# A change to a kernel

A Trainium2 kernel in raw Bass. Each change is traced through the code before it is run; then its result is given, and at the end why.

## The inputs

From the reference program:

~~~python
kernel_name = 'mk_gnn_preln_d4_gnn_r8_5c631a'
~~~

The reference program's inputs, by name, type and shape:

~~~text
x: float32 [12500, 64]
src: int32 [200000]
dst: int32 [200000]
edge_attr_64: float32 [200000, 64]
edge_weight: float32 [200000]
edge_weight_n2: float32 [200000]
L0_gnn_msg_W1: float32 [192, 64]
L0_gnn_msg_b1: float32 [64]
L0_gnn_msg_W2: float32 [64, 64]
L0_gnn_msg_b2: float32 [64]
L0_gnn_upd_W1: float32 [128, 64]
L0_gnn_upd_b1: float32 [64]
L0_gnn_upd_W2: float32 [64, 64]
L0_gnn_upd_b2: float32 [64]
L1_gnn_W: float32 [64, 64]
L1_gnn_b: float32 [64]
L1_gnn_deg_coeff: float32 [2]
L1_gnn_coeff_param: float32 [3]
L1_gnn_scale_param: float32 [1]
L2_gnn_W1_l: float32 [64, 64]
L2_gnn_b1_l: float32 [64]
L2_gnn_W1_r: float32 [64, 64]
L2_gnn_W2_l: float32 [64, 64]
L2_gnn_b2_l: float32 [64]
L2_gnn_W2_r: float32 [64, 64]
L3_gnn_attn_w: float32 [128, 1]
L3_gnn_lin_w: float32 [64, 128]
L3_gnn_lin_b: float32 [64]
~~~

## The kernel

This version passes the check below. Parts that the changes do not touch are left out, as marked.

~~~python
from contextlib import ExitStack
import concourse.bass as bass
from concourse import mybir
P = 128
D = 64
TPC = 8
CE = P * TPC
U = 8
LEAD = 4
HOTS = 4
KEPT = 2
KRING = 6
EARLY = (2, 3)
GT = 10
XG = 42
NEG = -1.0e30
BIG = 1.0e30
TOP = 96
SB = 256
TG = 30
GE = P * TG
KF = 5
PC = 7
JP = TG // 2
# ... lines 25 to 30 stand in the diff
AX = mybir.AxisListType.X
class Step:
    def __init__(self, sem):
        self.sem, self.before = sem, 0
    def at(self, g):
        return self.before + g + 1
def gnn_kernel(nc, a, out):
    N, E = a["x"].shape[0], a["src"].shape[0]
    def loop(eng, start, end):
        return nc.Fori(start, end, engines=bass.OrderedEngineSet([eng.engine]), hint_back_edge=True)
    C = -(-E // CE)
    NG = -(-(N + P) // (2 * P * GT)) * 2
    NT = NG * GT
    NPAD = NT * P
    FULL, TAIL = N // P, N % P
    HALF = C // 2
    TWICE = C * CE - E
    assert C % 2 == 0 and C * KEPT % TPC == 0 and HALF <= P and TWICE % TPC == 0 and TAIL and E >= CE and (C - 1) * CE < E
    DUP = TWICE // TPC
    NGR = -(-E // GE)
    NSB = -(-N // SB)
    TWICE_G = NGR * GE - E
    assert NGR % 2 and NSB % 2 and NSB // 2 == 24 and E >= GE
    with ExitStack() as ctx:
        def sb(name, shape, dt=F32):
            return ctx.enter_context(nc.sbuf_tensor(name, shape, dt))
        def sem(name):
            return ctx.enter_context(nc.semaphore(name))
        def dram(name, shape, dt=F32):
            return nc.dram_tensor(name, shape, dt, kind="Internal").ap()
        msg_src = dram("msg_src", (NPAD, D))
# ... lines 62 to 67 stand in the diff
        iota_kept = dram("iota_kept", (1, JP * (NSB + P) * 2), BF16)
        rec_f = dram("rec_f", (NGR, P, TG))
        srow = dram("srow", (NGR, NSB * P), BF16)
        dcol = dram("dcol", (NGR, P, NSB))
        pair_rows = dram("pair_rows", (NSB, 2, NGR * P), BF16)
        bcol = dram("bcol", (P, NGR * NSB))
        soft = dram("soft", (NPAD, D + 2))
        QUADS = C * KEPT // TPC
        kept_rows = dram("kept_rows", (C, P, KEPT * D))
        soft_dst = dram("soft_dst", (NPAD, 1))
        X = sb("X", [P, NT, D])
        acc = sb("acc", [P, NPAD])
        keep = sb("keep", [P, NT * D])
# ... lines 81 to 86 stand in the diff
        lower = sb("lower", [P, P])
        trash = sb("trash", [P, 1])
        small = sb("small", [P, 32])
        gbase = sb("gbase", [P, NGR])
        gbase0 = sb("gbase0", [P, NGR])
        gbase_i = sb("gbase_i", [1, NGR], I32)
        gstate = sb("gstate", [P, 16])
        cmax = sb("cmax", [P, NSB])
# ... lines 95 to 104 left out
        iota_p1 = sb("iota_p1", [P, 2])
# ... lines 106 to 121 left out
        rdeg = sb("rdeg", [P, NT])
        ps = ctx.enter_context(nc.psum_tensor("ps", [P, 8, 512], F32))
        edge_cols = ExitStack()
        dstf = edge_cols.enter_context(nc.sbuf_tensor("dstf", [P, C, TPC], F32))
        srci = edge_cols.enter_context(nc.sbuf_tensor("srci", [P, C, TPC], I32))
        s_held = sem("held")
        def hold(eng):
            eng.sem_inc(s_held, 1)
        def bc(v, shape):
            return v.broadcast_to(shape)
        ld = sem("loads")
        loads, index_loads = [], []
        ld_index, ld_weights, ld_groups, records_saved = sem("index_loads"), sem("weight_loads"), sem("group_loads"), sem("records_saved")
        def col(v):
            return v.rearrange("(a b) -> a b", b=1)
        def row(v):
# ... lines 138 to 140 left out
        s_z = sem("zeroed")
        with nc.Block() as block:
# ... lines 143 to 180 left out
            s_i = sem("iotas")
            @block.gpsimd
            def _(pool):
                pool.memset(ident[:], 0.0).then_inc(s_i, 1)
# ... lines 185 to 197 left out
                pool.iota(iota_p1[:], [[P, 2]], base=1, channel_multiplier=1, allow_small_or_imprecise_dtypes=True).then_inc(s_i, 1)
# ... lines 199 to 206 left out
            def _(dve):
                dve.memset(X[:, FULL:NT, :], 0.0).then_inc(s_z, 1)
# ... lines 209 to 220 left out
                dve.tensor_copy(ident_b[:], ident[:]).then_inc(s_z, 1)
# ... lines 222 to 225 left out
        s_ones = sem("ones_row")
        out_sem = [[sem(f"rows_out{k}_{s}") for s in range(2)] for k in range(2)]
# ... lines 228 to 250 left out
        def phase(name, take, plan, rows, early=None, counting=None):
            with ExitStack() as scratch:
                used = []
                def pair(n, shape):
                    return [scratch.enter_context(nc.sbuf_tensor(f"{name}_{n}{k}", shape, F32)) for k in range(2)]
# ... lines 256 to 264 left out
                def done(ins, step):
                    if step not in steps:
                        steps[step] = Step(sem("node_" + step))
                    if step not in used:
                        used.append(step)
                    ins.then_inc(steps[step].sem, 1)
                def after(eng, step, g, back=0):
                    if step not in steps:
                        steps[step] = Step(sem("node_" + step))
                    if not (isinstance(g, int) and g < back):
                        eng.wait_ge(steps[step].sem, steps[step].at(g - back))
# ... lines 276 to 278 left out
                def store(k):
                    table, buf, cols, step, _ = rows[k]
                    def f(sp, g, s, turn):
                        after(sp, step, g)
                        hold(sp)
                        with nc.allow_non_contiguous_dma("a column of scores"):
                            sp.dma_start(node_rows(table, g), group_of(T, g)[:, :, 0:cols] if buf == "T" else src_of[buf][s][:, :, 0:cols]).then_inc(out_sem[k][s], 16)
# ... lines 286 to 308 left out
                    done(dve.tensor_tensor(tN[s][:], tN[s][:], group_of(keepN, g), ALU.add), "pre")
# ... lines 310 to 329 left out
                    done(dve.tensor_tensor(tN[s][:], tN[s][:], group_of(keepN, g), ALU.add), "pre")
# ... lines 331 to 530 left out
                if take in ("prop", "sage1", "sage2"):
                    @block.gpsimd
                    def _(pool):
                        for g in range(NG):
                            nodes = slice(g * (GT * P), (g + 1) * (GT * P))
                            if take != "prop":
                                after(pool, "sums", g)
                            done(pool.memset(acc[0:TOP, nodes], 0.0), "zeroed")
                            if take == "sage2":
                                done(pool.memset(acc[TOP:TOP + 1, nodes], NEG), "no_max")
# ... lines 541 to 545 left out
        s_acc0 = sem("acc_zeroed")
        gathered = [sem(f"gathered{k}") for k in range(U)]
        stored = [sem(f"kept_stored{k}") for k in range(KRING)]
        s_const, n_const = sem("constant_columns"), [0]
        s_next = sem("next_bases")
        n_next = [0]
        def zero_records():
            half = REC0 + 3300
            with nc.Block() as block:
                @block.vector
                def _(dve):
                    dve.memset(acc[:, REC0:half], 0.0).then_inc(s_acc0, 1)
                @block.gpsimd
                def _(pool):
                    pool.memset(acc[:, half:REC1], 0.0).then_inc(s_acc0, 1)
                    pool.memset(acc[:, DST0:DST1], 0.0).then_inc(s_acc0, 1)
        def move_bases(dve, to_start):
            if to_start:
                dve.tensor_copy(base_bc[:], base0[:]).then_inc(s_next, 1)
            else:
# ... lines 566 to 574 stand in the diff
                kept_in = [scope.enter_context(nc.semaphore(f"{name}_kept{h}")) for h in range(U if kept else 0)]
                FETCHED = TPC - kept
                def buf(n, shape, dt=F32, k=2):
                    return [scope.enter_context(nc.sbuf_tensor(f"{name}_{n}{i}", shape, dt)) for i in range(k)]
                B = {"G": buf("G", [P, TPC, cols], k=U), "idx": buf("idx", [P, TPC], I32, k=U),
                     "OH": buf("OH", [P, TPC, P], k=HOTS), "drel": buf("drel", [P, TPC])}
                if win_table is not None:
# ... lines 582 to 590 stand in the diff
                        if "msg" in B:
                            for m in B["msg"]:
                                dve.memset(m[:, :, D:D + 1], 1.0).then_inc(s_const, 1)
                            n_const[0] += len(B["msg"])
                            dve.wait_ge(s_const, n_const[0])
                        move_bases(dve, True)
                rounds = nc.values_load(rounds_i[0:1, 0:1], min_val=1, max_val=NT)
                with nc.Fori(0, rounds) as r:
                    def at(c, back=0):
                        return c + (1 + U - back)
                    def chunks(eng, *stages):
                        def iteration(i, k, hi):
                            for lag, body in stages:
                                s = k - lag
                                if s < hi and not (isinstance(i, int) and i * U + s < 0):
                                    body((i * U) + s, s % U, i + (s // U + 1), isinstance(i, int) and i * U + s == C - 1)
                        for k in range(U):
                            iteration(0, k, U)
                        with loop(eng, 1, C // U) as i:
                            for k in range(U):
                                iteration(i, k, U)
                        for k in range(C % U + max(lag for lag, _ in stages)):
                            iteration(C // U, k, C % U)
                    def wait_gather(eng, h, turn):
                        if kept:
                            eng.wait_ge(kept_in[h], turn * 16)
                        eng.wait_ge(gathered[h], turn * (16 * FETCHED))
                    def wait_loads(eng, h, turn):
                        eng.wait_ge(loaded[h % 2], turn * (U // 2 * load_inc) + (h // 2 + 1 - U // 2) * load_inc)
                    K = dict(S=S, B=B, at=at, rows_user=rows_user, oh_user=oh_user, wait_gather=wait_gather, wait_loads=wait_loads, chunks=chunks)
                    def run(eng, key):
                        chunks(eng, *[(lag, lambda c, h, turn, last, f=f: f(K, eng, c, h, turn)) for lag, f in programs[key]])
                    def gather(eng, c, h, turn):
                        eng.wait_ge(S[rows_user], at(c, U))
                        eng.wait_ge(S["idx"], at(c))
                        hold(eng)
                        for j in range(FETCHED):
                            if j % 2 == 0 and paces[j // 2]:
                                user, back = paces[j // 2]
                                if not (isinstance(c, int) and at(c, back) <= 0):
                                    eng.wait_ge(S[user], at(c, back))
                                    hold(eng)
                            gather_tile(eng, h, j)
                    def gather_tile(eng, h, j):
                        eng.indirect_dma_start(B["G"][h][:, j, :], None, src_table, bass.IndirectOffsetOnAxis(
                            ap=B["idx"][h][:, j:j + 1], axis=0)).then_inc(gathered[h], 16)
                    with nc.Block() as block:
                        if load_inc:
                            @block.sync
                            def _(sp):
                                def body(c, h, turn, last):
                                    b = h % 2
                                    if win_table is not None:
                                        first = sp.value_load(base_i[0:1, bass.ds(c, 1)], min_val=0, max_val=N)
                                        sp.wait_ge(S[win_user], at(c, 2))
                                        hold(sp)
                                        with nc.allow_non_contiguous_dma("a window's column"):
                                            sp.dma_start(B["win"][b][:], win_table[bass.ds(first, P), 0:wcols]).then_inc(loaded[b], 16)
                                    if edges:
                                        sp.wait_ge(S["edge_turned"], at(c, 2))
                                        hold(sp)
# ... lines 652 to 657 stand in the diff
                                    sp.dma_start(B["G"][h][:, FETCHED:TPC, :].rearrange("p j d -> p (j d)"), kept_rows[bass.ds(c, 1)].rearrange("o p n -> p (o n)")).then_inc(kept_in[h], 16)
                                chunks(sp, *([(0, load_kept)] if kept else []), (2, body))
                        @block.gpsimd
                        def _(eng):
                            chunks(eng, (0, lambda c, h, turn, last: gather(eng, c, h, turn)))
                        @block.vector
                        def _(dve):
                            for s in S.values():
                                dve.sem_inc(s, U)
                            run(dve, "dve")
                            dve.wait_ge(S[last_stage], at(C - 1))
# ... lines 669 to 675 left out
                    with nc.Block() as block:
                        @block.gpsimd
                        def _(eng):
                            landed = [(C // U + (k < C % U)) * (16 * FETCHED) for k in range(U)]
# ... lines 680 to 683 left out
                        def _(sp):
                            for s in [*S.values(), *loaded, *kept_in, s_held]:
# ... lines 686 to 688 left out
        def wide(v, m):
            return v.rearrange("p (j o) -> p j o", o=1).broadcast_to([P, TPC, m])
        iota_all = iota_f[:].rearrange("p (o n) -> p o n", o=1).broadcast_to([P, TPC, P])
        banks = lambda b: ps[:, b:b + 2, :].rearrange("p b q -> p (b q)").rearrange("p (j n) -> p j n", n=P)
        def one_hot(K, dve, c, h, turn):
            S, B, at, b = K["S"], K["B"], K["at"], h % 2
            dve.tensor_scalar(B["drel"][b][:], cols_of(dstf, c), base_bc[:, bass.ds(c, 1)], None, ALU.subtract).then_inc(S["drel"], 1)
            dve.wait_ge(S[K["oh_user"]], at(c, HOTS))
            dve.wait_ge(S["drel"], at(c))
            dve.tensor_tensor(B["OH"][h % HOTS][:], iota_all, wide(B["drel"][b][:], P), ALU.is_equal).then_inc(S["oh"], 1)
        def copy_indices(K, act, c, h, turn):
            S, B, at = K["S"], K["B"], K["at"]
            act.wait_ge(S[K["rows_user"]], at(c, U))
            hold(act)
            act.activation(B["idx"][h][:], cols_of(srci, c), ACT.Copy).then_inc(S["idx"], 1)
        def turn_one_hot(K, pe, c, h, turn):
            S, B, at, b = K["S"], K["B"], K["at"], h % 2
            pe.wait_ge(S["oh"], at(c))
            pe.wait_ge(S["oht"], at(c, 1))
# ... lines 708 to 718 stand in the diff
            for j in range(TPC):
                ins = pe.matmul(ps[0:m, 6 + h % 2, 0:P], rows(j), B["OH"][h % HOTS][:, j, :], start=(j == 0), stop=(j == TPC - 1))
            ins.then_inc(S["sums"], 1)
        def add_sums(K, dve, m, c, h):
            S, at = K["S"], K["at"]
            first = dve.value_load(base_i[0:1, bass.ds(c, 1)], min_val=0, max_val=N)
            dve.wait_ge(S["sums"], at(c))
            dve.wait_ge(S["acc"], at(c, 1))
            w = acc[0:m, bass.ds(first, P)]
            dve.tensor_tensor(w, w, ps[0:m, 6 + h % 2, 0:P], ALU.add).then_inc(S["acc"], 1)
# ... lines 729 to 736 stand in the diff
            dve.wait_ge(S["wp_rest"], at(c))
            dve.tensor_copy(mid, B["wrest"][b][:]).then_inc(S["wp_mid"], 1)
            dve.wait_ge(S["wp_mid"], at(c))
            dve.tensor_tensor(lo, B["wrest"][b][:], mid, ALU.subtract).then_inc(S["wp_lo"], 1)
        def msg_dve(K, dve, c, h, turn):
            S, B, at, b = K["S"], K["B"], K["at"], h % 2
            dve.wait_ge(S["pre"], at(c))
            dve.wait_ge(S["sums"], at(c, 2))
            K["wait_gather"](dve, h, turn)
            dve.tensor_tensor(B["msg"][b][:, :, 0:D], ps[:, 4 + b, :].rearrange("p (j d) -> p j d", d=D), B["G"][h][:], ALU.add).then_inc(S["summed"], 1)
# ... lines 747 to 755 stand in the diff
            act.wait_ge(S["summed"], at(c))
# ... lines 757 to 763 stand in the diff
            for q in range(TPC // 2):
                ins = pe.transpose(banks(2)[:, q, :], B["edge"][b][:, 2 * q:2 * q + 2, :].rearrange("p j d -> p (j d)"), ident[:])
            ins.then_inc(S["edge_turned"], 1)
        def msg_pe(K, pe, c, h, turn):
            S, B, at, b = K["S"], K["B"], K["at"], h % 2
            pe.wait_ge(S["edgeT"], at(c))
            pe.wait_ge(S["oht"], at(c))
            pe.wait_ge(S["wp_lo"], at(c))
            pe.wait_ge(S["summed"], at(c, 2))
            for q in range(TPC // 2):
                pe.matmul(ps[:, 4 + b, 2 * q * D:(2 * q + 2) * D], B["edgeT"][b][:, q, :], w_edge[:], start=True, stop=False)
                for j in (2 * q, 2 * q + 1):
                    for k in range(3):
                        ins = pe.matmul(ps[:, 4 + b, j * D:(j + 1) * D], B["OHT"][b][:, j, :], B["winp"][b][:, k * D:(k + 1) * D],
                                        start=False, stop=(k == 2 and j % 2 == 1))
            ins.then_inc(S["pre"], 1)
        def msg_pe_sum(K, pe, c, h, turn):
            S, B, at, b = K["S"], K["B"], K["at"], h % 2
            pe.wait_ge(S["msg"], at(c))
            sum_by_node(K, pe, lambda j: B["msg"][b][:, j, :], D + 1, c, h)
        def by_group(v, lo, n):
            return v[lo:lo + n * GE].rearrange("(g p j) -> p g j", p=P, j=TG)
        REC0, REC1, KEPT0 = C * TPC, C * TPC + NGR * KF * TG // 2, 4 * C * TPC + 3 * C + NT
        DST0 = KEPT0 + 2 * NGR * TG
        DST1 = DST0 + NGR * TG
        def in_acc(lo, dt=F32):
            return acc[:, lo:lo + NGR * TG].bitcast(dt).rearrange("p (g j) -> p g j", j=TG)
        g_src_i, g_dst_i, g_ew, g_ew2, g_dst = in_acc(REC0, I32), in_acc(REC0 + NGR * TG, I32), in_acc(KEPT0), in_acc(KEPT0 + NGR * TG), in_acc(DST0)
        recs = acc[:, REC0:REC1].bitcast(BF16).rearrange("p (g k j) -> p g k j", k=KF, j=TG)
        kept_G = [acc[:, lo:lo + TPC * D].rearrange("p (j d) -> p j d", d=D) for lo in (REC1, DST1, DST1 + TPC * D, KEPT0, KEPT0 + TPC * D, KEPT0 + 2 * TPC * D)]
        assert REC1 + TPC * D <= 4 * C * TPC and DST1 + 2 * TPC * D <= NPAD
        def store_kept(pool, q):
            pool.wait_ge(gathered[q % KRING], (q // KRING + 1) * (16 * TPC))
            per = TPC // KEPT
            pool.dma_start(kept_rows[q * per:(q + 1) * per].rearrange("c p n -> p c n"), kept_G[q % KRING].rearrange("p (c j) d -> p c (j d)", j=KEPT)).then_inc(stored[q % KRING], 16)
        def gather_kept(pool, lo, hi):
            for q in range(lo, hi):
                if q >= KRING:
                    pool.wait_ge(stored[q % KRING], (q // KRING) * 16)
                for t in range(TPC):
                    c, j = q * (TPC // KEPT) + t // KEPT, TPC - KEPT + t % KEPT
                    pool.indirect_dma_start(kept_G[q % KRING][:, t, :], None, msg_src, bass.IndirectOffsetOnAxis(
# ... lines 806 to 808 left out
        def group_setup():
            with ExitStack() as scope:
                def buf(n, shape, dt=F32):
                    return scope.enter_context(nc.sbuf_tensor("g_" + n, shape, dt))
# ... lines 813 to 816 left out
                made, cut, turned, plus, weighed = (scope.enter_context(nc.semaphore("g_" + n)) for n in ("made", "cut", "turned", "plus", "weighed"))
# ... lines 818 to 899 left out
        def need(eng, sem, value):
            if not (isinstance(value, int) and value <= 0):
                eng.wait_ge(sem, value)
        def clear_beside(pool):
            for lo, hi in ((0, REC0), (REC1 + TPC * D, KEPT0), (KEPT0 + 3 * TPC * D, DST0), (DST1 + 2 * TPC * D, NPAD)):
                pool.memset(acc[:, lo:hi], 0.0).then_inc(s_acc0, 1)
        def finish_kept(pool):
# ... lines 907 to 911 left out
            pool.memset(acc[:, REC1:REC1 + TPC * D], 0.0).then_inc(s_acc0, 1)
            pool.memset(acc[:, DST1:DST1 + 2 * TPC * D], 0.0).then_inc(s_acc0, 1)
            pool.memset(acc[:, KEPT0:KEPT0 + 3 * TPC * D], 0.0).then_inc(s_acc0, 1)
            pool.inc_swdge_sem(gathered[0:KRING], [n * (16 * TPC) for n in count], mode="sub")
        def build_slots(name, groups, depth, final):
            with ExitStack() as scope:
                S = {n: scope.enter_context(nc.semaphore(f"{name}_{n}")) for n in
                     "oh fields tot tots carry cnt most prod rank dlo off inside late slot ohslot routed base ids turned rows".split()}
                iota_in = scope.enter_context(nc.semaphore(f"{name}_iota_in"))
                loaded = [scope.enter_context(nc.semaphore(f"{name}_loaded{k}")) for k in range(depth)]
                left = [scope.enter_context(nc.semaphore(f"{name}_left{k}")) for k in range(depth)]
                def buf(n, shape, dt=F32, k=depth):
                    return [scope.enter_context(nc.sbuf_tensor(f"{name}_{n}{i}", shape, dt)) for i in range(k)]
# ... lines 925 to 929 left out
                oh, carry, totS = buf("oh", [P, JP, NSB, 2], BF16), buf("carry", [TG, JP, NSB, 2], BF16), buf("totS", [TG, NSB, 2], BF16)
# ... lines 931 to 938 left out
                def at(g, back=0):
                    return g + (1 + depth - back)
                def every(eng, *stages):
# ... lines 942 to 958 left out
                def sp_body(sp, g, b, turn):
                    sp.wait_ge(S["fields"], at(g, depth))
                    hold(sp)
                    sp.dma_start(recb[b][:].rearrange("p k j -> p (k j)"), rec_b[bass.ds(g, 1)].rearrange("o p n -> p (o n)")).then_inc(loaded[b], 16)
                    sp.dma_start(recf[b][:], rec_f[bass.ds(g, 1)].rearrange("o p n -> p (o n)")).then_inc(loaded[b], 16)
# ... lines 964 to 972 left out
                def dve_body(dve, g, b, turn):
# ... lines 974 to 978 left out
                    else:
                        field, target = lambda k: recb[b][:, k, :], recf[b][:]
                        dve.wait_ge(loaded[b], (turn + 1) * 32)
                    dve.tensor_tensor(oh[b][:], iota_s[:], over_s(field(0), NSB), ALU.is_equal).then_inc(S["oh"], 1)
# ... lines 983 to 985 left out
                    dve.wait_ge(S["oh"], at(g))
# ... lines 987 to 1008 left out
                    dve.tensor_tensor(ohslot[b][:], iota_slot[:], over_s(slot[b][:], P), ALU.is_equal).then_inc(S["ohslot"], 1)
# ... lines 1010 to 1012 left out
                def act_body(act, g, b, turn):
                    act.wait_ge(S["tot"], at(g))
                    act.wait_ge(S["carry"], at(g, depth))
                    act.activation(totS[b][:], ps[0:TG, 0, 0:NSB].rearrange("p (s o) -> p s o", o=1).broadcast_to([TG, NSB, 2]), ACT.Copy).then_inc(S["tots"], 1)
                def act_store(act, g, b, turn):
# ... lines 1018 to 1020 left out
                    act.activation(ids[b][:], ps[:, 4 + b, 0:2 * NSB], ACT.Copy).then_inc(S["ids"], 1)
                def act_rows(act, g, b, turn):
                    act.wait_ge(S["turned"], at(g))
                    act.wait_ge(left[b], turn * 80 + 80)
                    act.activation(rows[b][:], ps[0:2 * NSB, 6, 0:P // 2].bitcast(BF16), ACT.Copy).then_inc(S["rows"], 1)
                def pe_body(pe, g, b, turn):
                    pe.wait_ge(S["oh"], at(g))
# ... lines 1028 to 1051 left out
                with nc.Block() as block:
                    @block.sync
                    def _(sp):
# ... lines 1055 to 1060 left out
                        else:
                            with nc.allow_non_contiguous_dma("a row for every partition"):
                                sp.dma_start(flat(iota_s[:]), by_block.broadcast_to([P, JP * NSB * 2])).then_inc(iota_in, 16)
                                sp.dma_start(flat(iota_slot[:]), by_slot.broadcast_to([P, JP * P * 2])).then_inc(iota_in, 16)
# ... lines 1065 to 1178 left out
        def att_slots():
            with ExitStack() as scope:
                S = {n: scope.enter_context(nc.semaphore(f"att_{n}")) for n in
                     "block ohT flip0 flip1 ohs0 ohs1 gathered taken prod dot guard recip sim pos neg weight v hi rest mid lo summed red added".split()}
                rows_in = [scope.enter_context(nc.semaphore(f"att_rows_in{k}")) for k in range(4)]
                win_in = [scope.enter_context(nc.semaphore(f"att_win_in{k}")) for k in range(QS)]
                cols_in = scope.enter_context(nc.semaphore("att_cols_in"))
# ... lines 1186 to 1191 left out
                with nc.Fori(0, rounds) as r:
                    with ExitStack() as inner:
                        def buf(n, shape, dt=F32, k=2):
                            return [inner.enter_context(nc.sbuf_tensor(f"att_{n}{i}", shape, dt)) for i in range(k)]
# ... lines 1196 to 1207 left out
                        def sp_load(sp, i, s):
# ... lines 1209 to 1211 left out
                            sp.dma_start(rows[s % 4][:, :, 0:m * P], pair_rows[bass.ds(b, 1), :, q * PC * P:(q * PC + m) * P].broadcast_to([P, 2, m * P])).then_inc(rows_in[s % 4], 16)
# ... lines 1213 to 1216 left out
                        def act_block(act, b, k):
# ... lines 1218 to 1223 left out
                            act.activation(own[k][:, 1, :], base[:, :, one].rearrange("p g o -> p (g o)"), ACT.Copy, scale=coef[:, 11:12]).then_inc(S["block"], 1)
# ... lines 1225 to 1228 left out
                        def act_take(act, i, s):
# ... lines 1230 to 1232 left out
                            act.activation(C_[s % 4][:, 0:m, :], ps[:, 2 + s % 2, 0:m * W65].rearrange("p (c d) -> p c d", d=W65), ACT.Copy).then_inc(S["taken"], 1)
# ... lines 1234 to 1237 left out
                        def act_one_hots(act, i, s):
# ... lines 1239 to 1241 left out
                            act.activation(ohs[s % 4][:, 0:HALVES, :], turned(0, HALVES), ACT.Copy).then_inc(S["ohs0"], 1)
                            if m > HALVES:
                                act.wait_ge(S["flip1"], seconds(b, q) + 1)
                                act.activation(ohs[s % 4][:, HALVES:m, :], turned(1, m - HALVES), ACT.Copy).then_inc(S["ohs1"], 1)
                        def act_hi(act, i, s):
# ... lines 1247 to 1249 left out
                            act.activation(Vp[s % 4][:, 0:m, 0:D], V[s % 4][:, 0:m, :], ACT.Copy).then_inc(S["hi"], 1)
                        def act_mid(act, i, s):
                            b, q, n, m = place(i, s)
                            act.wait_ge(S["rest"], n + 1)
                            act.activation(Vp[s % 4][:, 0:m, D:2 * D], V[s % 4][:, 0:m, :], ACT.Copy).then_inc(S["mid"], 1)
# ... lines 1255 to 1310 left out
                        def dve_add(dve, i, s):
# ... lines 1312 to 1314 left out
                            dve.wait_ge(S["summed"], n + 1)
# ... lines 1316 to 1351 left out
                        def pe_sum(pe, i, s):
# ... lines 1353 to 1362 left out
                            ins.then_inc(S["summed"], 1)
# ... lines 1364 to 1388 left out
        def slot_sums(name):
            with ExitStack() as scope:
                S = {n: scope.enter_context(nc.semaphore(f"{name}_{n}")) for n in "ohT ohd gathered taken summed red turned added coff coh csum cadd".split()}
                chunk_in = gathered[0:2]
                rows_in = [scope.enter_context(nc.semaphore(f"{name}_rows_in{k}")) for k in range(RING)]
                cols_in = [scope.enter_context(nc.semaphore(f"{name}_cols_in{k}")) for k in range(2)]
# ... lines 1395 to 1405 left out
                with nc.Fori(0, rounds) as r:
                    with ExitStack() as inner:
                        def buf(n, shape, dt=F32, k=2):
                            return [inner.enter_context(nc.sbuf_tensor(f"{name}_{n}{i}", shape, dt)) for i in range(k)]
# ... lines 1410 to 1417 left out
                        def sp_load(sp, i, s):
# ... lines 1419 to 1423 left out
                            if q % BATCH == 0:
# ... lines 1425 to 1427 left out
                                sp.dma_start(rows[ring][:, 0:w], srow[bass.ds(g, 1), 2 * q * P:2 * q * P + w].broadcast_to([P, w])).then_inc(rows_in[ring], 16)
# ... lines 1429 to 1443 left out
                        def dve_reduce(dve, i, s):
# ... lines 1445 to 1448 left out
                            dve.wait_ge(S["summed"], n + 1)
# ... lines 1450 to 1467 left out
                        def dve_chunk(dve, i, s):
# ... lines 1469 to 1472 left out
                            dve.tensor_scalar(chunk_off[k][:], chunk_dst[:, bass.ds(n, 1), :].rearrange("p o j -> p (o j)"), base_bc[:, bass.ds(n + (C - XG), 1)], None, ALU.subtract).then_inc(S["coff"], 1)
# ... lines 1474 to 1476 left out
                            dve.tensor_tensor(chunk_oh[k][:], chunk_iota[:], pairs, ALU.is_equal).then_inc(S["coh"], 1)
# ... lines 1478 to 1501 left out
                        def act_take(act, i, s):
# ... lines 1503 to 1505 left out
                            act.activation(G[s % RING][:, 0:m, :], ps[:, s % RING, 0:m * 3 * D].rearrange("p (c n) -> p c n", c=m), ACT.Copy).then_inc(S["taken"], 1)
# ... lines 1507 to 1518 left out
                        def pe_sum(pe, i, s):
# ... lines 1520 to 1528 left out
                            ins.then_inc(S["summed"], 1)
# ... lines 1530 to 1571 left out
        def soft_act_prep(K, act, c, h, turn):
            S, B, at, b = K["S"], K["B"], K["at"], h % 2
            act.wait_ge(S["oh_turned"], at(c))
# ... lines 1575 to 1577 left out
            act.activation(B["OHT"][b][:], banks(0), ACT.Copy).then_inc(S["oht"], 1)
        def soft_act_ratio(K, act, c, h, turn):
            S, B, at, b = K["S"], K["B"], K["at"], h % 2
            act.wait_ge(S["em"], at(c))
            act.activation(B["Q"][b][:, 0:TOP], B["q"][b][:, 7:8].broadcast_to([P, TOP]), ACT.Exp).then_inc(S["ratio"], 1)
# ... lines 1583 to 1586 left out
        def soft_pe_spread(K, pe, c, h, turn):
            S, B, at, b = K["S"], K["B"], K["at"], h % 2
            pe.wait_ge(S["em"], at(c))
            pe.wait_ge(S["oht"], at(c))
# ... lines 1591 to 1603 left out
        def soft_pe_rows(K, pe, c, h, turn):
# ... lines 1605 to 1607 left out
            pe.matmul(ps[0:TOP + 1, 5, b * P:(b + 1) * P], B["Q"][b][:], ident[:], start=True, stop=True).then_inc(S["rows"], 1)
        def soft_pe_sum(K, pe, c, h, turn):
            pe.wait_ge(K["S"]["msg"], K["at"](c))
            sum_by_node(K, pe, lambda j: K["B"]["msg"][h % 2][:, j, :], D + 1, c, h)
        def soft_dve_old(K, dve, c, h, turn):
# ... lines 1613 to 1617 left out
            dve.tensor_copy(B["mrow"][b][:], acc[TOP:TOP + 1, bass.ds(first, P)]).then_inc(S["mrow"], 1)
        def soft_dve_top(K, dve, c, h, turn):
# ... lines 1620 to 1622 left out
            dve.wait_ge(S["oht"], at(c))
# ... lines 1624 to 1654 left out
        def soft_dve_msg(K, dve, c, h, turn):
            S, B, at, b = K["S"], K["B"], K["at"], h % 2
            dve.wait_ge(S["ex"], at(c))
            dve.wait_ge(S["sums"], at(c, 2))
            dve.tensor_tensor(B["msg"][b][:], B["G"][h][:, :, 0:D + 1], wide(B["e"][b][:, 4], D + 1), ALU.mult).then_inc(S["msg"], 1)
        def soft_dve_add(K, dve, c, h, turn):
            S, B, at, b = K["S"], K["B"], K["at"], h % 2
            first = dve.value_load(base_i[0:1, bass.ds(c, 1)], min_val=0, max_val=N)
            w = acc[0:D + 1, bass.ds(first, P)]
            dve.wait_ge(S["rows"], at(c))
            dve.wait_ge(S["acc"], at(c, 1))
            dve.tensor_tensor(w, w, ps[0:D + 1, 5, b * P:(b + 1) * P], ALU.mult).then_inc(S["scaled"], 1)
            dve.wait_ge(S["sums"], at(c))
            dve.wait_ge(S["scaled"], at(c))
            dve.tensor_tensor(w, w, ps[0:D + 1, 6 + b, 0:P], ALU.add).then_inc(S["acc"], 1)
        def soft_dve_row(K, dve, c, h, turn):
# ... lines 1671 to 1673 left out
            hold(dve)
            dve.tensor_copy(acc[TOP:TOP + 1, bass.ds(first, P)], ps[TOP:TOP + 1, 5, b * P:(b + 1) * P]).then_inc(S["top_row"], 1)
# ... lines 1676 to 1679 left out
        counts = ExitStack()
        count_s = counts.enter_context(nc.sbuf_tensor("count_s", [P, JP, NSB, 2], BF16))
        count_slot = counts.enter_context(nc.sbuf_tensor("count_slot", [P, JP, P, 2], BF16))
        s_counted = sem("counted")
        def count_tiles(pool):
            pool.iota(count_s[:], [[0, JP], [1, NSB], [0, 2]], base=0, channel_multiplier=0, allow_small_or_imprecise_dtypes=True).then_inc(s_counted, 1)
            pool.iota(count_slot[:], [[0, JP], [1, P], [0, 2]], base=1, channel_multiplier=0, allow_small_or_imprecise_dtypes=True).then_inc(s_counted, 1)
            pool.wait_ge(s_counted, 2)
        phase("enter", None, {"v": [(0, "xc"), (0, "var"), (1, "own"), (0, "h"), (1, "dst_row")],
                              "a": [(0, "square"), (0, "std"), (1, "src_row"), (0, "hT")],
# ... lines 1690 to 1695 stand in the diff
        s_kept = sem("dst_kept")
        c_v, c_a, c_p = sem("setup_dve"), sem("setup_act"), sem("setup_pe")
        with nc.Block() as block:
            @block.gpsimd
            def _(pool):
                pool.wait_ge(ld_index, 16 * len(index_loads))
                gather_kept(pool, 0, EARLY[0])
            @block.sync
            def _(sp):
                for t, v in ((g_src_i, a["src"]), (g_dst_i, a["dst"]), (g_ew, a["edge_weight"]), (g_ew2, a["edge_weight_n2"])):
                    sp.dma_start(t[:, 0:NGR - 1, :], by_group(v, 0, NGR - 1)).then_inc(ld_groups, 16)
                    sp.dma_start(t[:, NGR - 1:NGR, :], by_group(v, E - GE, 1)).then_inc(ld_groups, 16)
                sp.wait_ge(c_v, 12)
                sp.dma_start(dst_kept[:], dstf[:].rearrange("p c j -> p (c j)")).then_inc(s_kept, 16)
# ... lines 1710 to 1715 stand in the diff
                dve.tensor_copy(dstf[:], dsti).then_inc(c_v, 1)
                dve.wait_ge(c_v, 1)
                dve.tensor_reduce(lo_hi[:, 0, :], dstf[:], AX, ALU.min).then_inc(c_v, 1)
                dve.tensor_reduce(lo_hi[:, 1, :], dstf[:], AX, ALU.max).then_inc(c_v, 1)
                dve.tensor_copy(coef[:, 6:7], coef[:, 5:6]).then_inc(c_v, 1)
                dve.wait_ge(c_v, 4)
                dve.scalar_tensor_tensor(coef[:, 7:8], coef[:, 6:7], -1.0, coef[:, 6:7], ALU.mult, ALU.min).then_inc(c_v, 1)
                dve.tensor_reduce(coef[:, 8:9], coef[:, 2:5], AX, ALU.max).then_inc(c_v, 1)
# ... lines 1724 to 1733 left out
                dve.memset(dstf[0:DUP, C - 1, :], -4.0 * P).then_inc(c_v, 1)
# ... lines 1735 to 1742 left out
                for k in range(4):
                    dst = (base_bc[:], hi_bc)[k // 2]
# ... lines 1745 to 1747 left out
                dve.tensor_tensor(hi_bc, hi_bc, base_bc[:], ALU.subtract).then_inc(c_v, 1)
                dve.tensor_copy(base0[:], base_bc[:])
                dve.tensor_copy(base_i[:], base_bc[0:1, :]).then_inc(c_v, 1)
                dve.wait_ge(c_v, 26)
                dve.tensor_reduce(small[:, 6:7], hi_bc, AX, ALU.max).then_inc(c_v, 1)
                dve.tensor_scalar(lim, iota_f[:, 0:NT], float(P), None, ALU.mult).then_inc(c_v, 1)
# ... lines 1754 to 1757 left out
                dve.wait_ge(c_v, 30)
                dve.tensor_copy(rounds_i[:], small[0:1, 7:8]).then_inc(c_v, 1)
                dve.wait_ge(c_v, 31)
            @block.scalar
            def _(act):
                act.wait_ge(c_v, 7)
                act.activation(coef[:, 10:13], coef[:, 2:5], ACT.Exp).then_inc(c_a, 1)
# ... lines 1765 to 1770 stand in the diff
                for k in range(4):
                    pe.transpose(ps[0:HALF, k, 0:P], lo_hi[:, k // 2, (k % 2) * HALF:(k % 2 + 1) * HALF], ident[:])
                pe.transpose(ps[0:D, 4, 0:D + 1], w_msg2[:], ident[0:D + 1, 0:D + 1])
                pe.transpose(ps[0:D, 5, 0:D], w_lin[:, 0:D], ident[0:D, 0:D])
                pe.transpose(ps[0:D, 6, 0:D], w_lin[:, D:2 * D], ident[0:D, 0:D]).then_inc(c_p, 1)
                pe.wait_ge(c_v, 19)
                for k in range(4):
# ... lines 1778 to 1794 stand in the diff
        phase("after_msg", "msg", {"v": [(4, "rest"), (2, "xc"), (1, "z"), (2, "var"), (2, "h"), (3, "wh"), (1, "x_msg"), (3, "norm2"), (4, "lo")],
                                   "a": [(2, "square"), (2, "std"), (0, "sums"), (2, "hT"), (1, "zT"), (4, "mid"), (3, "wh_square"), (3, "norm"), (3, "hi")],
                                   "p": [(1, "mean"), (2, "turned"), (1, "z_turned"), (3, "own"), (1, "upd")]},
              [(att, "T", 3 * (D + 1), "pieces", 4)])
        att_slots()
        chunks_kept = ExitStack()
        chunk_src = chunks_kept.enter_context(nc.sbuf_tensor("chunk_src", [P, XG, TPC], I32))
        chunk_dst = chunks_kept.enter_context(nc.sbuf_tensor("chunk_dst", [P, XG, TPC], F32))
        chunk_iota = chunks_kept.enter_context(nc.sbuf_tensor("chunk_iota", [P, TPC // 2, P, 2], BF16))
        first_edge = XG * GE - (C - XG) * CE
        whole, part = first_edge // CE, first_edge % CE // TPC
        assert XG % 2 == 0 and 0 <= first_edge and whole < XG and part % 32 == 0
        s_chunks, s_masked = sem("chunk_columns"), sem("chunks_masked")
        with nc.Block() as block:
            @block.sync
            def _(sp):
                sp.dma_start(chunk_src[:].rearrange("p c j -> p (c j)"), src_kept[:, (C - XG) * TPC:]).then_inc(s_chunks, 16)
                sp.dma_start(chunk_dst[:].rearrange("p c j -> p (c j)"), dst_kept[:, (C - XG) * TPC:]).then_inc(s_chunks, 16)
                sp.wait_ge(s_chunks, 32)
            @block.vector
            def _(dve):
                dve.tensor_copy(chunk_iota[:], iota_f[:].rearrange("p (o n t) -> p o n t", o=1, t=1).broadcast_to([P, TPC // 2, P, 2])).then_inc(s_masked, 1)
# ... lines 1817 to 1826 left out
        phase("after_sage1", "sage1", {"v": [(1, "mean"), (2, "rest"), (2, "own"), (2, "lo")], "a": [(0, "sums"), (1, "hi"), (2, "mid"), (1, "hT")],
# ... lines 1828 to 1830 left out
        chunks_kept.close()
        tables.close()
        dstf = edge_cols.enter_context(nc.sbuf_tensor("dstf_again", [P, C, TPC], F32))
        srci = edge_cols.enter_context(nc.sbuf_tensor("srci_again", [P, C, TPC], I32))
        again = sem("edge_columns_again")
        with nc.Block() as block:
            @block.sync
            def _(sp):
                sp.dma_start(dstf[:].rearrange("p c j -> p (c j)"), dst_kept[:]).then_inc(again, 16)
# ... lines 1840 to 1845 left out
        edge_pass("soft", "drel oh idx oh_turned oht mrow old top new u l em ratio spread rows e1 e2 e3 e4 ex msg scaled top_row sums acc",
# ... lines 1847 to 1853 left out
                  rows_user="msg", win_user="em", win_table=soft_dst, wcols=1, paces=(None, ("spread", U - 2), ("oh_turned", U - 4), ("sums", U - 1)))
        edge_cols.close()
        phase("leave", "soft", {"v": [(1, "soft")], "a": [(0, "sums")], "p": [(1, "mean")]}, [])
        s_out = sem("out")
# ... lines 1858 to 1878 left out
~~~

## The check

Each version is built for the chip and then run in the instruction-level simulator with its race detector on. The run must end, and the outputs must be finite and agree with the reference within bounds. A version can fail by a data race, a semaphore race, a deadlock, NaN or inf, wrong values, a read of memory that it has not written, or a refusal by the build. The simulator fills memory that was never written with NaN and refuses most reads of bytes that still belong to an earlier tile. The race detector takes semaphore waits and drains, with what follows from them, as order. Queue order serves between TensorE's matmuls and transposes, except in the row-tile case below; on another engine it does not order a compute instruction's write after an earlier compute instruction's read, whatever the distance. It also counts as data races, when nothing orders them, two engines on one PSUM bank and 32-partition quadrant, reads included; two matmuls from different row tiles of one tiling mode into one bank and quadrant; and two Pool instructions in which different Q7 cores both read or both write the same 16 partitions, the cores being counted from each operand's start partition. A wait on an engine's compute instruction covers its earlier compute instructions. Most reads of SBUF or PSUM bytes last written under another tensor's name are refused, padding included.

## Change 1, to the kernel above

~~~diff
--- before.py
+++ after.py
@@ -25,6 +25,7 @@
 ROUND = 12582912.0
 F32 = mybir.dt.float32
 I32 = mybir.dt.int32
+I16 = mybir.dt.int16
 BF16 = mybir.dt.bfloat16
 ALU = mybir.AluOpType
 ACT = mybir.ActivationFunctionType
@@ -62,6 +63,8 @@
         msg_dst = dram("msg_dst", (NPAD, D))
         att = dram("att", (NPAD, 3 * (D + 1)), BF16)
         dst_kept = dram("dst_kept", (P, C * TPC))
+        DT = -(-C * TPC // P)
+        dst_rows = dram("dst_rows", (DT * P // TPC, CE), I16)
         src_kept = dram("src_kept", (P, C * TPC), I32)
         sage_rows = dram("sage_rows", (NPAD, 3 * D), BF16)
         rec_b = dram("rec_b", (NGR, P, KF * TG), BF16)
@@ -81,6 +84,7 @@
         base_bc = sb("base_bc", [P, C])
         base0 = sb("base0", [P, C])
         base_i = sb("base_i", [1, C], I32)
+        node_of = sb("node_of", [P, C])
         rounds_i = sb("rounds_i", [1, 1], I32)
         ident = sb("ident", [P, P])
         iota_f = sb("iota_f", [P, P])
@@ -566,9 +570,10 @@
                 dve.tensor_scalar(base_bc[:], base_bc[:], float(P), float(N), ALU.add, ALU.min).then_inc(s_next, 1)
             dve.drain()
             dve.tensor_copy(base_i[:], base_bc[0:1, :]).then_inc(s_next, 1)
+            dve.tensor_scalar(node_of[:], base_bc[:], iota_p1[:, 0:1], -1.0, ALU.add, ALU.add).then_inc(s_next, 1)
             dve.drain()
         def edge_pass(name, stages, src_table, cols, bufs, programs, rows_user, oh_user="sums", win_user="pre",
-                      last_stage="acc", win_table=None, wcols=0, edges=False, oht=F32, kept=0, paces=()):
+                      last_stage="acc", win_table=None, wcols=0, edges=False, by_row=False, oht=F32, kept=0, paces=()):
             with ExitStack() as scope:
                 S = {n: scope.enter_context(nc.semaphore(f"{name}_{n}")) for n in stages.split()}
                 loaded = [scope.enter_context(nc.semaphore(f"{name}_loaded{k}")) for k in range(2)]
@@ -582,9 +587,11 @@
                     B["win"], B["OHT"] = buf("win", [P, wcols]), buf("OHT", [P, TPC, P], oht)
                 if edges:
                     B["edge"] = buf("edge", [P, TPC, D])
+                if by_row:
+                    B["row"] = buf("row", [P, CE], I16)
                 for n, shape, dt, k in bufs:
                     B[n] = buf(n, shape, dt, k)
-                load_inc = 16 * ((win_table is not None) + edges)
+                load_inc = 16 * ((win_table is not None) + edges + by_row)
                 with nc.Block() as block:
                     @block.vector
                     def _(dve):
@@ -652,6 +659,11 @@
                                         lo = E - CE if last else c * CE
                                         rows = a["edge_attr_64"][bass.ds(lo, CE), :].rearrange("(p j) d -> p j d", j=TPC)
                                         sp.dma_start(B["edge"][b][:], rows).then_inc(loaded[b], 16)
+                                    if by_row:
+                                        sp.wait_ge(S["oht"], at(c, 2))
+                                        hold(sp)
+                                        with nc.allow_non_contiguous_dma("a row for every partition"):
+                                            sp.dma_start(B["row"][b][:], dst_rows[bass.ds(c, 1), :].broadcast_to([P, CE])).then_inc(loaded[b], 16)
                                 def load_kept(c, h, turn, last):
                                     sp.wait_ge(S[rows_user], at(c, U))
                                     hold(sp)
@@ -708,11 +720,11 @@
             for j in range(TPC):
                 ins = pe.transpose(banks(0)[:, j, :], B["OH"][h % HOTS][:, j, :], ident[:])
             ins.then_inc(S["oh_turned"], 1)
-        def take_one_hot(K, act, c, h, turn, user):
-            S, B, at, b = K["S"], K["B"], K["at"], h % 2
-            act.wait_ge(S["oh_turned"], at(c))
-            act.wait_ge(S[user], at(c, 2))
-            act.activation(B["OHT"][b][:], banks(0), ACT.Copy).then_inc(S["oht"], 1)
+        def row_one_hot(K, dve, c, h, turn, user):
+            S, B, at, b = K["S"], K["B"], K["at"], h % 2
+            K["wait_loads"](dve, h, turn)
+            dve.wait_ge(S[user], at(c, 2))
+            dve.tensor_scalar(B["OHT"][b][:].rearrange("p j n -> p (j n)"), B["row"][b][:], node_of[:, bass.ds(c, 1)], None, ALU.is_equal).then_inc(S["oht"], 1)
         def sum_by_node(K, pe, rows, m, c, h):
             S, B, at = K["S"], K["B"], K["at"]
             pe.wait_ge(S["acc"], at(c, 2))
@@ -729,8 +741,7 @@
         def msg_dve_split(K, dve, c, h, turn):
             S, B, at, b = K["S"], K["B"], K["at"], h % 2
             hi, mid, lo = (B["winp"][b][:, k * D:(k + 1) * D] for k in range(3))
-            K["wait_loads"](dve, h, turn)
-            dve.wait_ge(S["pre"], at(c, 2))
+            row_one_hot(K, dve, c, h, turn, "pre")
             dve.tensor_copy(hi, B["win"][b][:]).then_inc(S["wp_hi"], 1)
             dve.wait_ge(S["wp_hi"], at(c))
             dve.tensor_tensor(B["wrest"][b][:], B["win"][b][:], hi, ALU.subtract).then_inc(S["wp_rest"], 1)
@@ -747,9 +758,9 @@
         def msg_dve_add(K, dve, c, h, turn):
             add_sums(K, dve, D + 1, c, h)
         def msg_act_prep(K, act, c, h, turn):
-            take_one_hot(K, act, c, h, turn, "pre")
             S, B, at, b = K["S"], K["B"], K["at"], h % 2
             act.wait_ge(S["edge_turned"], at(c))
+            act.wait_ge(S["pre"], at(c, 2))
             act.activation(B["edgeT"][b][:], banks(2)[:, 0:TPC // 2, :], ACT.Copy).then_inc(S["edgeT"], 1)
         def msg_act(K, act, c, h, turn):
             S, B, at, b = K["S"], K["B"], K["at"], h % 2
@@ -757,7 +768,6 @@
             act.activation(B["msg"][b][:, :, 0:D], B["msg"][b][:, :, 0:D], ACT.Relu).then_inc(S["msg"], 1)
         def msg_pe_prep(K, pe, c, h, turn):
             S, B, at, b = K["S"], K["B"], K["at"], h % 2
-            turn_one_hot(K, pe, c, h, turn)
             K["wait_loads"](pe, h, turn)
             pe.wait_ge(S["edgeT"], at(c, 1))
             hold(pe)
@@ -1690,6 +1700,8 @@
                               "p": [(1, "own"), (1, "src"), (0, "turned"), (1, "dst")]},
               [(msg_src, "rowsrc", D, "src_row", 1), (msg_dst, "tN", D, "dst_row", 1)], early=load_indices, counting=count_tiles)
         work = acc[:, 4 * C * TPC:]
+        rows_made = work[:, 3 * C + NT:3 * C + NT + DT * P // 2].bitcast(I16).rearrange("p (k n) -> p k n", n=P)
+        s_row_turn, s_row_cast, s_rows = sem("dst_rows_turned"), sem("dst_rows_cast"), sem("dst_rows_stored")
         lo_hi = work[:, 0:2 * C].rearrange("p (k c) -> p k c", k=2)
         hi_bc = work[:, 2 * C:3 * C]
         lim = work[:, 3 * C:3 * C + NT]
@@ -1710,6 +1722,9 @@
                 sp.wait_ge(ld_index, 16 * len(index_loads))
                 sp.dma_start(src_kept[:], srci[:].rearrange("p c j -> p (c j)")).then_inc(s_kept, 16)
                 sp.wait_ge(s_kept, 32)
+                sp.wait_ge(s_row_cast, 4)
+                sp.dma_start(dst_rows.rearrange("r (j n) -> (r j) n", n=P).rearrange("(k q) n -> q k n", q=P), rows_made).then_inc(s_rows, 16)
+                sp.wait_ge(s_rows, 16)
             @block.vector
             def _(dve):
                 dve.wait_ge(ld_index, 16 * len(index_loads))
@@ -1765,6 +1780,10 @@
                 act.activation(coef[:, 7:8], coef[:, 7:8], ACT.Exp).then_inc(c_a, 1)
                 act.wait_ge(c_a, 2)
                 act.activation(coef[:, 7:8], coef[:, 7:8], ACT.Ln, bias=small[:, 1:2]).then_inc(c_a, 1)
+                for k in range(4):
+                    n = min(4, DT - 4 * k)
+                    act.wait_ge(s_row_turn, k + 1)
+                    act.activation(rows_made[:, 4 * k:4 * k + n, :], ps[:, k, 0:n * P].rearrange("p (k n) -> p k n", n=P), ACT.Copy).then_inc(s_row_cast, 1)
             @block.tensor
             def _(pe):
                 pe.wait_ge(c_v, 3)
@@ -1778,17 +1797,23 @@
                     pe.matmul(ps[:, k, 0:HALF], bc(small[0:HALF, 2 + k:3 + k], [HALF, P]), ident[0:HALF, 0:HALF],
                               start=True, stop=True)
                 pe.matmul(ps[0:D + 1, 7, 0:D], w_msg2T[:], w_upd1[:], start=True, stop=True).then_inc(c_p, 1)
+                pe.wait_ge(c_v, 24)
+                for k in range(DT):
+                    n = min(P, C * TPC - k * P)
+                    ins = pe.transpose(ps[0:n, k // 4, k % 4 * P:(k % 4 + 1) * P], dstf[:].rearrange("p c j -> p (c j)")[:, k * P:k * P + n], ident[:])
+                    if k % 4 == 3 or k == DT - 1:
+                        ins.then_inc(s_row_turn, 1)
         group_setup()
         build_slots("slots", NGR, 2, True)
         counts.close()
         zero_records()
-        edge_pass("msg", "drel oh idx oh_turned oht edge_turned edgeT wp_hi wp_rest wp_mid wp_lo pre summed msg sums acc", msg_src, D,
+        edge_pass("msg", "drel oh idx oht edge_turned edgeT wp_hi wp_rest wp_mid wp_lo pre summed msg sums acc", msg_src, D,
                   [("edgeT", [2 * D, TPC // 2, P], F32, 2), ("msg", [P, TPC, D + 1], F32, 2),
                    ("winp", [P, 3 * D], BF16, 2), ("wrest", [P, D], F32, 2)],
                   {"dve": [(LEAD, one_hot), (LEAD + 1, msg_dve_split), (LEAD + 2, msg_dve), (LEAD + 3, msg_dve_add)], "act": [(0, copy_indices), (LEAD + 1, msg_act_prep), (LEAD + 2, msg_act)],
                    "pe": [(LEAD + 1, msg_pe_prep), (LEAD + 2, msg_pe), (LEAD + 3, msg_pe_sum)]},
-                  rows_user="summed", win_user="wp_rest", win_table=msg_dst, wcols=D, edges=True, oht=BF16, kept=KEPT,
-                  paces=(("sums", U), ("oh_turned", U - 3), ("pre", U - 2)))
+                  rows_user="summed", win_user="wp_rest", win_table=msg_dst, wcols=D, edges=True, by_row=True, oht=BF16, kept=KEPT,
+                  paces=(("sums", U), ("edge_turned", U - 3), ("pre", U - 2)))
         edge_cols.close()
         tables = ExitStack()
         T = tables.enter_context(nc.sbuf_tensor("T", [P, NT, 3 * (D + 1)], BF16))
~~~

### Trace

1. Hunks in order.
   - `I16` is added.
   - DRAM `dst_rows` is added with `DT = -(-C*TPC // P)`.
   - SBUF `node_of` [P, C] is added.
   - `move_bases` gains a write of `node_of`, with an `s_next` increment.
   - `edge_pass` gains `by_row`, buffers `row` [P, CE] int16 twice, 16 more in `load_inc`, and a broadcast DMA from `dst_rows`.
   - `take_one_hot` (ACT from PSUM banks 0-1) is replaced by `row_one_hot` (DVE from SBUF). `msg_dve_split` and `msg_act_prep` follow, and `msg_pe_prep` loses `turn_one_hot`.
   - Setup gains `rows_made`, a view of `acc`, and three semaphores. It also gains PE transposes of `dstf`, ACT casts and an SP store.
   - The "msg" stage list loses `oh_turned`, and one pace changes to `edge_turned`.

2. Sizes. `NSB // 2 == 24` with NSB odd gives NSB = 49, so N lies in 12289..12544, NG = 10, NT = 100 and NPAD = 12800. The asserts are met by E = 200000: C = 196, NGR = 53 and DUP = 88. Then C*TPC = 1568, DT = 13 and HALF = 98. This E is the one of the inputs listed above; the overlaps below are checked symbolically as well.

3. `node_of`: `base_bc + iota_p1[:, 0:1] + (-1.0)`. `iota_p1` column 0 holds p + 1, so partition p holds base + p. It is a legal [P, 1] fp32 pointer scalar plus an immediate. `base_bc` is drained before the read, and a drain follows the write. Who waits on `s_next`? No printed line, so the extra increment disturbs nothing visible. Closed.

4. Layout of `dst_rows`. Transpose k puts column k*128 + q of `dstf` on partition q, so row t = c*8 + j holds the 128 values of (c, j). The store's `(r j)` row is k*128 + q. For c = 100, j = 3, t = 803, k = 6, q = 35, landing in `dst_rows` row 100 at offset 384. `row_one_hot` compares it as (j n) and yields 1 at partition dst - base, which is the transposed one-hot. Values are at most 12544, with -512 for the masked entries, so int16 holds them. The layout closes.

5. Window loads. `load_inc` becomes 48: window, edge and row each add 16 to `loaded[b]`. `wait_loads` with h = 0, turn 1 gives 4*48 - 3*48 = 48; h = 7 gives 192 + (4 - 4)*48 = 192. The full count is waited for. Is `row` rewritten too soon? SP waits `S["oht"]` at(c, 2), which is the increment of the DVE read of that slot. Closed.

6. Waits lost with `turn_one_hot`. It carried `pe.wait_ge(S["oh"], at(c))`, and `sum_by_node` reads `OH`. `msg_pe_sum` waits "msg", which ACT gives after "summed" by DVE, a later DVE instruction than `one_hot` of the same c. A wait on an engine's compute instruction covers its earlier compute instructions, so `OH` is ready. `OHT` slot reuse waits "pre" at(c, 2), after PE's last read. `edgeT` keeps its own "pre" wait. Closed.

7. PE banks in setup. The new transposes overwrite banks 0..3 after `pe.wait_ge(c_v, 24)`. DVE copies those banks in `for k in range(4)`, then increments for the `hi_bc` subtract and the `base_i` copy, and waits for 26. With one increment per copy, the copies end by 24, which matches the wait. The masks of `dstf` precede the copies. The Trainium skill says DVE reading a bank that TensorE writes is a collision; this wait orders the pair. The last transpose, n = 32 with this E, fills only partitions 0..31 of bank 3, while the cast reads all 128. The earlier matmul gave all partitions columns 0..97; the rest depends on omitted phase code. Left open.

8. Where does `rows_made` live? `work = acc[:, 4 * C * TPC:]` and `rows_made = work[:, 3*C + NT : 3*C + NT + DT*P//2]`. Its start in `acc` is 4*C*TPC + 3*C + NT. `KEPT0` is `4 * C * TPC + 3 * C + NT`, the same expression. With this E it is columns 6960..7791, since DT*P//2 = 832.

9. Is that region free in this block? `g_ew` is `in_acc(KEPT0)`, columns 6960..8549. In this same Block, SP starts with `for t, v in (... (g_ew, a["edge_weight"]) ...)` and issues `sp.dma_start(t[:, 0:NGR - 1, :], ...).then_inc(ld_groups, 16)`. This writes columns 6960..8519. So the DMA of edge weights and the ACT casts write the same bytes of all 128 partitions, for any C that passes the asserts.

10. Does anything order the two writes? ACT waits `s_row_turn`, from PE, which waits `c_v` 24 from DVE. Printed DVE waits name `ld_index` and `c_v`. SP waits `c_v` 12, `ld_index`, `s_kept`, `s_row_cast` and `s_rows`, none of them on `ld_groups`. SP issue order is no help: the Trainium skill on DMA says the completion semaphore at its full count is what shows the data landed, and no printed line makes ACT depend on it. Some DVE lines are left out, but the printed chain carries no such wait. The two writers are unordered.

11. What follows if timing happens to separate them? If the weights land first, ACT replaces their first 832 columns with packed int16 destinations before `group_setup`, the next consumer after the block. If they land last, `dst_rows` can receive weight bits. Either order destroys one datum, so even an unseen wait would leave wrong values. Early gathers touch only `kept_G[0]` and `kept_G[1]`, at REC1 and DST1, clear of this region.

12. Weighing. Layout, counts, buffer reuse and the removed one-hot stage hold. Bank 3's partial read and the SBUF total remain unproven. The certain fault is `rows_made` lying exactly on `g_ew` while its load DMA is unordered with ACT's writes. With the detector on, the forecast is a data race first, with wrong values as the consequence behind it.

Verdict before the run: it fails with a data race (chance of passing: 4 in 100).

### Result

The version failed with a data race.

~~~text
RaceCondition: Single-core race (core 0)
WRITE(acc) without proper synchronization with prior op WRITE(acc) that updates group_loads to 80, but this WRITE only waited on group_loads >= 0. The prior op is SDMA packets on HWDGE queue of SP (qSPDynamicHW) engines 0,1,2,3,4,5,6,7,8,9,10,11,12,13,14,15 (#30 on engine 0).
Prior Instruction I-1039 :  SP DMACopy out=[dt.float32@acc_set+6960:[[12800, 128], [30, 52], [1, 30]]] in=[dt.float32@edge_weight_set:[[30, 128], [3840, 52], [1, 30]]] queue=qSPDynamicHW mode=Copy oob_is_err=True cce_op=AluOpType.bypass single_packet=False ant_dge_precooked=True  update:S[group_loads]+=16
Current Instruction I-1109 : ACT Activation wait:S[dst_rows_turned]>=1 out=[dt.int16@acc_set+13920:[[25600, 128], [1, 512]]] in=[dt.float32@ps_set:[[4096, 128], [1, 512]], 0, 1, 0] func=ActivationFunctionType.Copy  update:S[dst_rows_cast]++1
~~~

## Trying a fix

Steps 9 and 10 found this. The prior op, I-1039 at float column 6960, is the `g_ew` load; I-1109 at int16 offset 13920, the same column, is the first cast into `rows_made`. The rows need space outside both weight loads, so `DST0`, which receives neither index nor weight loads, serves.

~~~diff
--- before.py
+++ after.py
@@ -1701,5 +1701,5 @@
               [(msg_src, "rowsrc", D, "src_row", 1), (msg_dst, "tN", D, "dst_row", 1)], early=load_indices, counting=count_tiles)
         work = acc[:, 4 * C * TPC:]
-        rows_made = work[:, 3 * C + NT:3 * C + NT + DT * P // 2].bitcast(I16).rearrange("p (k n) -> p k n", n=P)
+        rows_made = acc[:, DST0:DST0 + DT * P // 2].bitcast(I16).rearrange("p (k n) -> p k n", n=P)
         s_row_turn, s_row_cast, s_rows = sem("dst_rows_turned"), sem("dst_rows_cast"), sem("dst_rows_stored")
         lo_hi = work[:, 0:2 * C].rearrange("p (k c) -> p k c", k=2)
~~~

`DST0` is 10140, so the rows take 10140..10971, past `g_ew2` and before `kept_G[1]` at 11730. `g_dst` is likely filled only in `group_setup`, after SP has waited for `s_rows`. No memory is added. The remaining risks are an unseen use of those columns and the cast's read of bank 3, where the last transpose fills only 32 partitions; earlier phases probably wrote the rest, so a pass is likely. Chance of passing: 77 in 100.

The patched version passed the check.

The run confirms that the cast and the edge weights no longer share bytes, so the patch cures the fault without adding a wait; it was not run on a chip. It gives up nothing printed, though no printed assert compares `DT * P // 2` with `NGR * TG` directly. A scoped `sbuf_tensor` is another place, if SBUF has room. On "earlier phases probably wrote the rest": this block writes all of bank 3's cast columns except 98..127 on partitions 98..127. That `g_dst` is unused here was guessed, since lines of this block and of `group_setup` are left out.

## Why change 1 failed

The check's rule decides: a DMA's write and an engine's write to the same bytes are a race when no wait or drain, nor what follows from them, orders the two. Before the change no ACT cast in this block wrote that region, so the load needed no order against one. A chip could be harmed too (not run): the Trainium skill's DMA page says only the full completion count shows that data has landed, and a cast after the weights overwrites what `group_setup` likely needs.

The trace in hindsight. The trace's forecast was right, and steps 8 to 10 decided it; the sizes of step 2 give the 6960, 12800 and 52 of the message.

Step 7 is false in "the rest depends on omitted phase code". For bank 3 the printed `pe.transpose(ps[0:HALF, k, 0:P], ...)` also writes columns 98 to 127 on partitions 0 to 97. Only partitions 98 to 127 there rest on unseen code. The step's count to 24 also rests on left-out copy lines.

The patched version keeps that bank 3 read and the change's SBUF buffers, so its pass settles both open doubts of step 12 for the simulator.

To carry over. When a change carves scratch from a shared tensor by a column expression, compare its start and width with every other view of that tensor live in the same block, in-flight DMA destinations included, and look for a wait on their completion semaphores.
